# A change to a kernel

A Trainium2 kernel in raw Bass. Each change is traced through the code before it is run; then its result is given, and at the end why.

## The inputs

From the reference program:

~~~python
kernel_name = 'mk_conv_seq_d4_conv_nhwc256_r2_e030a0'
~~~

The reference program's inputs, by name, type and shape:

~~~text
x: float32 [4, 64, 128, 128]
L0_conv_w1: float32 [16, 64]
L0_conv_bn1_gamma: float32 [16]
L0_conv_bn1_beta: float32 [16]
L0_conv_bn1_mean: float32 [16]
L0_conv_bn1_var: float32 [16]
L0_conv_x_min: float32 [16, 4]
L0_conv_x_max: float32 [16, 4]
L0_conv_y_min: float32 [16, 4]
L0_conv_y_max: float32 [16, 4]
L0_conv_bn2_gamma: float32 [64]
L0_conv_bn2_beta: float32 [64]
L0_conv_bn2_mean: float32 [64]
L0_conv_bn2_var: float32 [64]
L1_conv_ln1_w: float32 [4, 64]
L1_conv_ln1_b: float32 [4, 64]
L1_conv_ln2_w: float32 [4, 64]
L1_conv_ln2_b: float32 [4, 64]
L1_conv_w1: float32 [4, 2, 64, 64]
L1_conv_w2: float32 [4, 2, 64, 64]
L1_conv_b1: float32 [4, 2, 64]
L1_conv_b2: float32 [4, 2, 64]
L1_conv_mlp_w1: float32 [4, 64, 256]
L1_conv_mlp_b1: float32 [4, 256]
L1_conv_mlp_w2: float32 [4, 256, 64]
L1_conv_mlp_b2: float32 [4, 64]
L2_conv_w1: float32 [16, 64]
L2_conv_bn1_gamma: float32 [16]
L2_conv_bn1_beta: float32 [16]
L2_conv_bn1_mean: float32 [16]
L2_conv_bn1_var: float32 [16]
L2_conv_x_min: float32 [16, 4]
L2_conv_x_max: float32 [16, 4]
L2_conv_y_min: float32 [16, 4]
L2_conv_y_max: float32 [16, 4]
L2_conv_bn2_gamma: float32 [64]
L2_conv_bn2_beta: float32 [64]
L2_conv_bn2_mean: float32 [64]
L2_conv_bn2_var: float32 [64]
L3_conv_w1: float32 [16, 64]
L3_conv_bn1_gamma: float32 [16]
L3_conv_bn1_beta: float32 [16]
L3_conv_bn1_mean: float32 [16]
L3_conv_bn1_var: float32 [16]
L3_conv_x_min: float32 [16, 4]
L3_conv_x_max: float32 [16, 4]
L3_conv_y_min: float32 [16, 4]
L3_conv_y_max: float32 [16, 4]
L3_conv_bn2_gamma: float32 [64]
L3_conv_bn2_beta: float32 [64]
L3_conv_bn2_mean: float32 [64]
L3_conv_bn2_var: float32 [64]
~~~

## The kernel

This version passes the check below. Parts that the changes do not touch are left out, as marked.

~~~python
from contextlib import ExitStack
import numpy as np
import concourse.bass as bass
from concourse import mybir
F32 = mybir.dt.float32
F16 = mybir.dt.float16
I32 = mybir.dt.int32
ALU = mybir.AluOpType
ACT = mybir.ActivationFunctionType
AX = mybir.AxisListType
P = 128
B, C = 4, 64
NB = 4
K = C // NB
HALF = P // 2
# ... lines 16 to 20 left out
BANK = 512
BN1_EPS, BN2_EPS, LN_EPS = 1e-5, 1e-3, 1e-5
# ... lines 23 to 39 left out
def chain(eng, sem, count, ins):
    count[0] += 1
    ins.then_inc(sem, 1)
    eng.wait_ge(sem, count[0])
def box_layer(nc, tag, const, w, turns, src, dst, zd, K_UNROLL=8):
    CH8 = HALF * P // BANK
    with ExitStack() as ctx:
        def sb(name, shape):
            return ctx.enter_context(nc.sbuf_tensor(f"{tag}_{name}", shape, F32))
        def psum(name):
            return ctx.enter_context(nc.psum_tensor(f"{tag}_{name}", [P, BANK], F32))
        def sem(name):
            return ctx.enter_context(nc.semaphore(f"{tag}_{name}"))
# ... lines 53 to 63 left out
        s_par, s_step, s_sqrt, s_var, s_w1 = (sem(x) for x in ("par", "step", "sqrt", "var", "w1"))
        s_act0 = sem("act0")
        s_x = [sem("x0"), sem("x1")]
        s_z_mm, s_z_dve, s_z_act = sem("z_mm"), sem("z_dve"), sem("z_act")
        s_z_out = [sem("z_out0"), sem("z_out1")]
        def bc(a):
            return a.partition_broadcast(P)
        with ExitStack() as zctx:
            xc = zctx.enter_context(nc.sbuf_tensor(f"{tag}_xc", [P, 2, HALF * P], F32))
            zs = zctx.enter_context(nc.sbuf_tensor(f"{tag}_zs", [2 * K, 2, HALF * P], F32))
            with nc.Block() as block:
                @block.sync
                def _(sp):
                    par = [(delta[:], const[DELTA]), (ident[:], const[IDENT])]
                    for ax, (hi, lo) in enumerate((("p_max", "p_min"), ("q_max", "q_min"))):
                        for m, n in enumerate((hi, lo)):
                            par.append((edges[:, ax, m, :], bc(w[n].rearrange("k n -> (k n)"))))
                    for i, n in enumerate(("bn2_gamma", "bn2_beta", "bn2_mean", "bn2_var")):
                        par.append((bn2[:, i, :], bc(w[n])))
                    for i, n in enumerate(("bn1_gamma", "bn1_var")):
                        par.append((bn1r[:, i, :], bc(w[n])))
                    for i, n in enumerate(("bn1_gamma", "bn1_beta", "bn1_mean", "bn1_var")):
                        for h in range(2):
                            par.append((bn1c[h * K:(h + 1) * K, i:i + 1], w[n].rearrange("(k a) -> k a", a=1)))
                    for h in range(2):
                        par.append((w1t[h * C:(h + 1) * C, :], w["w1"].rearrange("k c -> c k")))
                    assert len(par) == N_PAR
                    def load(b):
                        if b >= 2:
                            sp.wait_ge(s_z_mm, CH8 * (b - 1))
                        for h in range(2):
                            sp.dma_start(xc[h * C:(h + 1) * C, b % 2, :].rearrange("c (p q) -> c p q", q=P),
                                         src["half"](b, h)).then_inc(s_x[b % 2], 16)
# ... lines 97 to 104 left out
                def _(dve):
# ... lines 106 to 108 left out
                    V.tensor_scalar(t2[:, 0, :], bn2[:, 3, :], BN2_EPS, None, ALU.add)
                    V.tensor_scalar(inv1[:], bn1r[:, 1, :], BN1_EPS, None, ALU.add)
                    V.tensor_scalar(inv1c[:], bn1c[:, 3:4], BN1_EPS, None, ALU.add)
# ... lines 112 to 115 left out
                    chain(dve, s_step, n, V.reciprocal(inv1c[:], inv1c[:]))
                    V.tensor_tensor(t2[:, 0, :], t2[:, 0, :], bn2[:, 0, :], ALU.mult)
                    V.tensor_tensor(inv1[:], inv1[:], bn1r[:, 0, :], ALU.mult)
                    chain(dve, s_step, n, V.tensor_tensor(inv1c[:], inv1c[:], bn1c[:, 0:1], ALU.mult))
                    for h in range(2):
                        V.tensor_tensor(w1bd[h * C:(h + 1) * C, h * K:(h + 1) * K], w1t[h * C:(h + 1) * C, :],
                                        inv1[h * C:(h + 1) * C, :], ALU.mult).then_inc(s_w1, 1)
                    chain(dve, s_step, n, V.tensor_tensor(bias1[:, 0:1], inv1c[:], bn1c[:, 2:3], ALU.mult))
                    V.tensor_tensor(bias1[:, 1:2], bn1c[:, 1:2], bias1[:, 0:1], ALU.subtract).then_inc(s_w1, 1)
                    V.tensor_tensor(bias2[:], t2[:, 0, :], bn2[:, 2, :], ALU.mult)
                    V.tensor_tensor(t2[:, 1, :], edges[:, 0, 0, :], edges[:, 0, 1, :], ALU.subtract)
                    chain(dve, s_step, n, V.tensor_tensor(t2[:, 2, :], edges[:, 1, 0, :], edges[:, 1, 1, :],
                                                          ALU.subtract))
                    V.tensor_tensor(bias2[:], bn2[:, 1, :], bias2[:], ALU.subtract)
                    chain(dve, s_step, n, V.tensor_tensor(t2[:, 1, :], t2[:, 1, :], t2[:, 2, :], ALU.mult))
                    chain(dve, s_step, n, V.reciprocal(t2[:, 2, :], t2[:, 1, :]))
                    V.tensor_tensor(scale2[:], t2[:, 0, :], t2[:, 2, :], ALU.mult)
                    dve.wait_ge(s_w1, 3)
                    for b in range(B):
                        for j in range(0, CH8, 2):
# ... lines 136 to 139 left out
                            V.tensor_scalar(zs[:, b % 2, j * BANK:(j + 1) * BANK], banks[t % 4][0:2 * K, :],
                                            bias1[:, 1:2], None, ALU.add).then_inc(s_z_dve, 1)
                @block.scalar
                def _(act):
# ... lines 144 to 147 left out
                    for b in range(B):
                        for j in range(1, CH8, 2):
# ... lines 150 to 153 left out
                            nc.scalar.activation(zs[:, b % 2, j * BANK:(j + 1) * BANK], banks[t % 4][0:2 * K, :],
                                                 ACT.Identity, bias=bias1[:, 1:2]).then_inc(s_z_act, 1)
                @block.tensor
                def _(pe):
                    pe.wait_ge(s_w1, 3)
                    for b in range(B):
                        pe.wait_ge(s_x[b % 2], 32 * (b // 2 + 1))
                        for j in range(CH8):
# ... lines 162 to 164 left out
                            nc.tensor.matmul(banks[t % 4][0:2 * K, :], w1bd[:], xc[:, b % 2, j * BANK:(j + 1) * BANK],
                                             start=True, stop=True).then_inc(s_z_mm, 1)
                @block.gpsimd
                def _(pool):
# ... lines 169 to 185 left out
        s_ld = [sem("ld0"), sem("ld1")]
        s_raw, s_taps, s_clip = sem("raw"), sem("taps"), sem("clip")
        s_f1, s_h1, s_f2, s_pre, s_sum, s_relu = (sem(n) for n in ("f1", "h1", "f2", "pre", "sum", "relu"))
        s_out = [sem(f"out{i}") for i in range(4)]
        all_sems = s_ld + [s_raw, s_taps, s_clip, s_f1, s_h1, s_f2, s_pre, s_sum, s_relu] + s_out
        with nc.Fori(0, K // K_UNROLL) as kk:
            with nc.Block() as block:
                @block.sync
                def _(sp):
# ... lines 195 to 213 left out
                def _(pool):
                    for u in range(K_UNROLL):
# ... lines 216 to 219 left out
                        nc.gpsimd.tensor_tensor(raw[:, u % 2], delta[:, None, None, :].broadcast_to([P, 4, NB, P]),
                                                e[:, :, :, None].broadcast_to([P, 4, NB, P]), ALU.add
                                                ).then_inc(s_raw, 1)
                @block.vector
                def _(dve):
                    n = [0]
                    V = nc.vector
                    def make_taps(u):
# ... lines 228 to 230 left out
                        chain(dve, s_clip, n, V.tensor_scalar(raw[:, u % 2], raw[:, u % 2], 0.0, 1.0, ALU.max, ALU.min))
                        if u >= 2:
                            dve.wait_ge(s_f2, B * (u - 1))
                        chain(dve, s_clip, n, V.tensor_tensor(taps[:, u % 2].rearrange("p a n i -> p a (n i)"),
                                                              r[:, :, 0], r[:, :, 1], ALU.subtract))
                        V.tensor_tensor(taps[:, u % 2, 1], taps[:, u % 2, 1],
                                        scale2[:, bass.ds(k * NB, NB)][:, :, None].broadcast_to([P, NB, P]),
                                        ALU.mult).then_inc(s_taps, 1)
                    make_taps(0)
                    for s in range(STEPS):
# ... lines 241 to 247 left out
                        V.tensor_tensor(pre[:, s % 2], banks[2 + s % 2].rearrange("p (n i) -> p n i", n=NB),
                                        bias2[:, bass.ds(k * NB, NB)][:, :, None].broadcast_to([P, NB, P]),
                                        ALU.add).then_inc(s_pre, 1)
# ... lines 251 to 255 left out
                        V.scalar_tensor_tensor(out=summed[:, s % 2], in0=pre[:, s % 2], scalar=0.0, in1=res,
                                               op0=ALU.max, op1=ALU.add).then_inc(s_sum, 1)
                @block.scalar
                def _(act):
# ... lines 260 to 274 left out
                def _(pe):
# ... lines 276 to 287 left out
                        if s >= 2:
                            pe.wait_ge(s_sum, s - 1)
                        if turns:
                            for j in range(NB):
                                nc.tensor.transpose(banks[4 + s % 2][:, j * P:(j + 1) * P], x[:, u % 2, b, j, :],
                                                    ident[:])
                        pe.wait_ge(s_h1, s + 1)
                        for j in range(NB):
                            h, t = half1[:, s % 2, j, :], taps[:, u % 2, 1, j, :]
                            mm = nc.tensor.matmul(banks[2 + s % 2][:, j * P:(j + 1) * P], t if turns else h,
                                                  h if turns else t, start=True, stop=True)
                        mm.then_inc(s_f2, 1)
                    first(0)
                    for s in range(STEPS):
                        if s + 1 < STEPS:
                            first(s + 1)
                        second(s)
# ... lines 305 to 310 stand in the diff
GROUPS = C // 4
HB = 8
BLOCKS = P // HB
STRIP = 2
# ... lines 315 to 322 stand in the diff
def inverse_bank(i):
# ... lines 324 to 360 stand in the diff
            return ctx.enter_context(nc.sbuf_tensor(f"a_{name}", shape, dtype))
        def sem(name):
            s = ctx.enter_context(nc.semaphore(f"a_{name}"))
            sems.append(s)
            return s
        sems = []
        bank = [ctx.enter_context(nc.psum_tensor(f"a_bank{i}", [P, BANK], F32)) for i in range(8)]
        x = sb("x", [P, C, P])
        y = sb("y", [P, C, P])
        m1 = y
        m2 = sb("m2", [P, C, P])
# ... lines 372 to 377 stand in the diff
        o1 = sb("o1", [P, 2, BANK])
        o2 = sb("o2", [P, 2, 4, 2, C])
# ... lines 380 to 392 stand in the diff
        mix1_b, mix1_b0 = sb("mix1_b", [P, 1]), sb("mix1_b0", [P, 1])
        mix2_b = sb("mix2_b", [P, 2, C])
        ln1 = sb("ln1", [P, 2])
        ln2 = sb("ln2", [P, 2])
        up, up_s = sb("up", [P, HID]), sb("up_s", [P, HID])
        up_w = sb("up_w", [P, 2, HID], F16)
        ident16 = sb("ident16", [P, P], F16)
        up_b = sb("up_b", [P, 2 * HC])
        down = sb("down", [P, 2, HC, P])
        down_b = sb("down_b", [P, C])
# ... lines 403 to 409 stand in the diff
        s_fh, s_xf, s_mix1, s_o1, s_mix2, s_o2 = (sem(n) for n in ("fh", "xf", "mix1", "o1", "mix2", "o2"))
        s_mag, s_top, s_masked, s_m = sem("mag"), sem("top"), sem("masked"), sem("m")
        s_ih, s_iy = sem("ih"), [sem("iy_dve"), sem("iy_act")]
        s_iw, s_x = sem("iw"), sem("x")
        s_root, s_xc, s_high, s_low = sem("root"), sem("xc"), sem("high"), sem("low")
        s_y2, s_tr, s_yc, s_up, s_hid, s_down, s_delta, s_back, s_xb, s_res = (
            sem(n) for n in ("y2", "tr", "yc", "up", "hid", "down", "delta", "back", "xb", "res"))
        def four(a):
            return a.rearrange("p (a b) -> p a b", a=4)
        with nc.Block() as block:
            @block.sync
            def _(sp):
                for t, i in ((ident, IDENT), (dft_w, DFT_W), (cos, COS), (sin, SIN), (idft_w, IDFT_W), (centre, CENTRE)):
                    sp.dma_start(t[:], const[i]).then_inc(s_const, 16)
                sp.wait_ge(s_const, 16 * 6)
            @block.vector
            def _(dve):
                dve.wait_ge(s_const, 16 * 6)
                nc.vector.tensor_copy(ident16[:], ident[:])
                nc.vector.memset(down[:], 0.0).then_inc(s_zero, 1)
                dve.wait_ge(s_zero, 1)
        for q in (s_const, s_zero):
            nc.gpsimd.sem_clear(q)
        nc.all_engine_barrier()
        with nc.Fori(0, B) as b:
            with nc.Block() as block:
                parts = [slice(i * C // LOADS, (i + 1) * C // LOADS) for i in range(LOADS)]
                @block.sync
                def _(sp):
                    for i, cs in enumerate(parts):
                        sp.dma_start(x[:, cs, :], src[b][:, cs, :]).then_inc(s_part[i], 16)
                @block.scalar
# ... lines 442 to 448 stand in the diff
                    V = nc.vector
# ... lines 450 to 463 stand in the diff
                with nc.Block() as block:
                    @block.sync
                    def _(sp):
                        with nc.allow_non_contiguous_dma("small weights"):
                            loads = []
                            for t, n in ((mix1, "w1"), (mix2, "w2")):
                                for rows in range(2):
                                    for cols in range(2):
                                        loads.append((t[rows * C:(rows + 1) * C, cols * C:(cols + 1) * C],
                                                      w[n][l, (rows + cols) % 2]))
                            loads.append((mix1_b[:], w["b1"][l].rearrange("r (c a) -> (r c) a", a=1)))
                            loads.append((mix2_b[:].rearrange("p r c -> p (r c)"),
                                          w["b2"][l].rearrange("r c -> (r c)").partition_broadcast(P)))
                            for t, n in ((ln1, "ln1"), (ln2, "ln2")):
                                for i in range(2):
                                    loads.append((t[i * C:(i + 1) * C, 0:1],
                                                  w[n + "_w"][l].rearrange("(c a) -> c a", a=1)))
                                loads.append((t[0:C, 1:2], w[n + "_b"][l].rearrange("(c a) -> c a", a=1)))
                            for i in range(2):
                                loads.append((up[i * C:(i + 1) * C, :], w["mlp_w1"][l]))
                            loads.append((up_b[:, 0:HC], w["mlp_b1"][l].rearrange("(j p) -> p j", p=P)))
                            for i in range(2):
                                loads.append((down[:, i, :, i * C:(i + 1) * C],
                                              w["mlp_w2"][l].rearrange("(j p) c -> p j c", p=P)))
                            loads.append((down_b[:], w["mlp_b2"][l].partition_broadcast(P)))
                            assert len(loads) == N_WLOAD
                            for o, i in loads:
                                sp.dma_start(o, i).then_inc(s_w, 16)
                    @block.gpsimd
                    def _(pool):
# ... lines 494 to 511 stand in the diff
                        V = nc.vector
                        for i in range(GROUPS):
                            if i == GROUPS - 2:
                                dve.wait_ge(s_w, 16 * N_WLOAD)
                                V.tensor_scalar(mix2[C:P, 0:C], mix2[C:P, 0:C], -1.0, None, ALU.mult)
                                chain(dve, s_step, n, V.tensor_scalar(mix1[C:P, 0:C], mix1[C:P, 0:C], -1.0, None, ALU.mult))
                                V.tensor_scalar(mix1_s[:], mix1[:], ln1[:, 0:1], None, ALU.mult)
                                chain(dve, s_step, n, V.tensor_scalar(up_s[:], up[:], ln2[:, 0:1], W_SCALE, ALU.mult,
                                                                      ALU.mult))
                                chain(dve, s_step, n, V.tensor_copy(up_w[:, 0, :], up_s[:]))
                                V.tensor_tensor(up_w[:, 1, :], up_s[:], up_w[:, 0, :], ALU.subtract
                                                ).then_inc(s_wscaled, 1)
                            dve.wait_ge(s_fw, i + 1)
                            ps, cs = four(bank[i % 2][:]), slice(4 * i, 4 * i + 4)
                            V.tensor_copy(g[:, :, 0, cs], ps[:, :, 0:KW].rearrange("p c k -> p k c"))
                            V.tensor_copy(g[:, 1:KW - 1, 1, cs], ps[:, :, KW:P].rearrange("p c k -> p k c")
                                          ).then_inc(s_g_dve, 1)
                        dve.wait_ge(s_wfold, 1)
                        V.tensor_copy(mix1_fold[:], bank[7][:, 0:P])
                        V.scalar_tensor_tensor(out=mix1_b0[:], in0=bank[5][:, 0:1], scalar=float(P), in1=mix1_b[:],
                                               op0=ALU.mult, op1=ALU.add)
                        V.tensor_tensor(up_b[:, HC:2 * HC], bank[5][:, 1:1 + HC], up_b[:, 0:HC], ALU.add
                                        ).then_inc(s_wready, 1)
                        for t in range(N_CHUNK + 3):
# ... lines 536 to 542 left out
                            if 0 <= j < N_CHUNK:
# ... lines 544 to 548 left out
                                V.tensor_tensor(o2[:, j % 2, 0:k].rearrange("p k r c -> p k (r c)"),
                                                four(bank[6 + j % 2][:])[:, 0:k],
                                                mix2_b[:].rearrange("p r c -> p (r c)")[:, None, :
                                                ].broadcast_to([P, k, P]), ALU.add).then_inc(s_o2, 1)
                            j = t - 3
                            if 0 <= j < N_CHUNK:
                                k = chunk(j)
                                dve.wait_ge(s_mag, j + 1)
                                V.tensor_tensor(top[:, j % 2, 0:k], mag[:, j % 2, 0:k, 0], mag[:, j % 2, 0:k, 1],
                                                ALU.max).then_inc(s_top, 1)
                                dve.wait_ge(s_top, j + 1)
                                col = 4 * j
                                V.scalar_tensor_tensor(
                                    out=m1[:, :, col:col + k].rearrange("p c k -> p k c"),
                                    in0=top[:, j % 2, 0:k], scalar=THR, in1=o2[:, j % 2, 0:k, 0],
                                    op0=ALU.is_gt, op1=ALU.mult)
                                if j >= 2:
                                    dve.wait_ge(s_m, j - 1)
                                V.scalar_tensor_tensor(
                                    out=im[:, j % 2, 0:k], in0=top[:, j % 2, 0:k], scalar=THR,
                                    in1=o2[:, j % 2, 0:k, 1], op0=ALU.is_gt, op1=ALU.mult).then_inc(s_masked, 1)
                        for i in range(0, GROUPS, 2):
                            dve.wait_ge(s_ih, i + 1)
                            V.tensor_copy(iy[:, 4 * i:4 * i + 4, :], four(bank[0][:])).then_inc(s_iy[0], 1)
                        def first_residual(i):
                            xb = x[:, :, i * HB:(i + 1) * HB]
# ... lines 575 to 594 stand in the diff
                                            ALU.subtract).then_inc(s_low, 1)
                        def second_residual(i):
                            xb = x[:, :, i * HB:(i + 1) * HB].rearrange("p c (q k) -> p k q c", q=2)
                            dve.wait_ge(s_back, i + 1)
# ... lines 599 to 627 stand in the diff
                        for i in range(GROUPS):
                            act.wait_ge(s_g_dve, i + 1)
                            A(g[:, :, 2, 4 * i:4 * i + 4], g[:, :, 0, 4 * i:4 * i + 4], ACT.Copy, scale=-1.0
                              ).then_inc(s_g_act, 1)
                        act.wait_ge(s_wready, 1)
                        for t in range(1, N_CHUNK + 3):
                            j = t - 1
                            if j < N_CHUNK:
                                cols = chunk(j) * P
                                act.wait_ge(s_mix1, j + 1)
                                if j >= 2:
                                    act.wait_ge(s_mix2, j - 1)
                                first = 0
                                if j == 0:
                                    A(o1[:, 0, 0:1], bank[4][:, 0:1], ACT.Relu, bias=mix1_b0[:])
                                    first = 1
                                A(o1[:, j % 2, first:cols], bank[4 + j % 2][:, first:cols], ACT.Relu, bias=mix1_b[:]
                                  ).then_inc(s_o1, 1)
                            j = t - 2
                            if 0 <= j < N_CHUNK:
                                k = chunk(j)
                                act.wait_ge(s_o2, j + 1)
                                if j >= 2:
                                    act.wait_ge(s_top, j - 1)
                                A(mag[:, j % 2, 0:k], o2[:, j % 2, 0:k], ACT.Abs).then_inc(s_mag, 1)
                            j = t - 3
                            if 0 <= j < N_CHUNK:
                                k, col = chunk(j), 4 * j
                                act.wait_ge(s_masked, j + 1)
                                ins = A(m2[:, :, col:col + k].rearrange("p c k -> p k c"), im[:, j % 2, 0:k],
                                        ACT.Copy, scale=-1.0)
                                if j < N_CHUNK - 1:
                                    lo = 1 if j == 0 else 0
                                    to = slice(HALF + col + lo, HALF + col + 4)
                                    A(m1[:, :, to].rearrange("p c k -> p k c"), im[:, j % 2, lo:4], ACT.Copy)
                                    ins = A(m2[:, :, to], m1[:, :, col + lo:col + 4], ACT.Copy)
                                ins.then_inc(s_m, 1)
# ... lines 665 to 675 stand in the diff
                                act.wait_ge(s_up, 4 * (i - 1))
                            A(yc[:, i % 2, :], bank[2][:].bitcast(F16), ACT.Copy).then_inc(s_yc, 1)
                        def high_part(i):
                            act.wait_ge(s_y2, i + 1)
# ... lines 680 to 692 stand in the diff
                                    if i >= 2 and j == 0:
                                        act.wait_ge(s_down, i - 1)
                                    A(hidden[:, i % 2, j, :], bank[4 + j][:], ACT.Gelu, scale=1.0 / W_SCALE,
                                      bias=up_b[:, HC + j % HC:HC + j % HC + 1]).then_inc(s_hid, 1)
                            if i + 1 < BLOCKS:
# ... lines 698 to 712 stand in the diff
                        for i in range(GROUPS):
                            if i >= 2:
                                pe.wait_ge(s_g_dve, i - 1)
                            for c in range(4):
                                mm = M(bank[i % 2][:, c * P:(c + 1) * P], y[:, 4 * i + c, :], dft_w[:], start=True,
                                       stop=True)
                            mm.then_inc(s_fw, 1)
                        pe.wait_ge(s_wscaled, 1)
                        M(bank[7][:, 0:P], centre[:], mix1_s[:], start=True, stop=True)
                        M(bank[5][:, 0:1], mix1[0:C, :], ln1[0:C, 1:2], start=True, stop=True)
                        for j in range(HC):
                            mm = M(bank[5][:, 1 + j:2 + j], up[0:C, j * P:(j + 1) * P], ln2[0:C, 1:2], start=True,
                                   stop=True)
                        mm.then_inc(s_wfold, 1)
                        for i in range(N_CHUNK + 2):
                            if i < N_CHUNK:
                                if i == 0:
# ... lines 730 to 771 left out
                        def inverse(i):
                            if i >= 2:
                                pe.wait_ge(s_x, inverse_before(i) + 1)
                            M(bank[inverse_bank(i)][:], idft_w[:], iy[:, :, i * HB:(i + 1) * HB], start=True, stop=True
                              ).then_inc(s_iw, 1)
                        def turn(i):
# ... lines 778 to 780 left out
                            for h in range(HB):
# ... lines 782 to 784 left out
                        def mlp_up(i):
                            pe.wait_ge(s_yc, i + 1)
                            for j in range(4):
                                if i >= 1:
                                    pe.wait_ge(s_hid, 4 * (i - 1) + j + 1)
                                for part in range(2):
                                    mm = M(bank[4 + j][:], up_w[:, part, j % HC * P:(j % HC + 1) * P],
                                           yc[:, i % 2, j // HC * BANK:(j // HC + 1) * BANK], start=part == 0,
# ... lines 793 to 802 left out
                        def turn_back(i):
                            pe.wait_ge(s_delta, i + 1)
                            pe.wait_ge(s_x, AHEAD)
                            if i >= 1:
                                pe.wait_ge(s_res, i)
                            for k in range(HB // 2):
# ... lines 809 to 811 left out
                        for i in range(AHEAD):
                            inverse(i)
                        turn(0)
                        for i in range(BLOCKS + 2):
                            if i < BLOCKS:
                                mlp_up(i)
                            if 0 <= i - 2 < BLOCKS:
                                turn_back(i - 2)
                            if i + AHEAD < BLOCKS:
                                inverse(i + AHEAD)
                            if i + 1 < BLOCKS:
                                turn(i + 1)
                            if 0 <= i - 1 < BLOCKS:
# ... lines 825 to 828 left out
            with nc.Block() as block:
                @block.sync
                def _(sp):
# ... lines 832 to 841 left out
def build(nc, ins, out):
    const = ins["constants"]
    part = {t: {n: ins[f"{t}_{n}"] for n in names} for t, names in LAYER_INPUTS.items()}
    def scratch(name, shape):
        return nc.dram_tensor(name, shape, F32, kind="Internal").ap()
    turned = [scratch(f"turned{i}", [B, P, C, P]) for i in range(3)]
    z = [scratch(f"z{i}", [B, K, P, P]) for i in range(3)]
    x = ins["x"]
# ... lines 850 to 861 left out
def kernel(**inputs):
# ... lines 863 to 865 left out
    names = ["x"] + [f"{t}_{n}" for t, ns in LAYER_INPUTS.items() for n in ns]
    arrays = {n: np.ascontiguousarray(inputs[n]) for n in names}
    arrays["constants"] = constants()
    aps = {n: nc.dram_tensor(f"in_{n}", a.shape, mybir.dt.from_np(a.dtype), kind="ExternalInput").ap()
           for n, a in arrays.items()}
    out = nc.dram_tensor("out", (B, C, P, P), F32, kind="ExternalOutput").ap()
# ... lines 872 to 874 left out
~~~

## The check

Each version is built for the chip and then run in the instruction-level simulator with its race detector on. The run must end, and the outputs must be finite and agree with the reference within bounds. A version can fail by a data race, a semaphore race, a deadlock, NaN or inf, wrong values, a read of memory that it has not written, or a refusal by the build. The simulator fills memory that was never written with NaN and refuses most reads of bytes that still belong to an earlier tile.

## Change 1, to the kernel above

~~~diff
--- before.py
+++ after.py
@@ -305,6 +305,7 @@
             for q in all_sems:
                 nc.gpsimd.sem_clear(q)
             nc.all_engine_barrier()
+PAIRS = 10
 N_PAR = 2 + 4 + 4 + 2 + 8 + 2
 N_CHUNK = 17
 N_WLOAD = 22
@@ -315,8 +316,9 @@
 SH = HB * STRIP
 STRIPS = BLOCKS // STRIP
 LOADS = 4
-AHEAD = 2 * STRIP
+AHEAD = 3 * STRIP
 W_SCALE = 64.0
+ROOT_STEPS = 14
 RSQRT_GUESS = 0x5F3759DF
 def chunk(i):
     return 4 if i < N_CHUNK - 1 else 1
@@ -324,37 +326,40 @@
     return i % 2 if i < AHEAD else 0
 def inverse_before(i):
     return i - 2 if i <= AHEAD else i - 1
-def squares(kind, t):
-    order = [(1, u) for u in range(AHEAD // STRIP)]
-    for i in range(BLOCKS + 3):
-        if i + AHEAD < BLOCKS and i % 2 == 1:
-            order.append((1, (i + AHEAD) // STRIP))
-        if i >= 4 and i % 2 == 0:
-            order.append((2, i // 2 - 2))
-    return order.index((kind, t)) + 1
-def inverse_root(nc, dve, step, n, stat, hs):
+def root_step(nc, dve, step, n, view, j):
     V = nc.vector
-    total, total_sq, v, r, mean = (stat[:, i, hs] for i in range(5))
-    V.tensor_scalar(mean, total, 1.0 / C, None, ALU.mult)
-    chain(dve, step, n, V.scalar_tensor_tensor(out=v, in0=total, scalar=-1.0 / (C * C), in1=total,
-                                               op0=ALU.mult, op1=ALU.mult))
-    chain(dve, step, n, V.scalar_tensor_tensor(out=v, in0=total_sq, scalar=1.0 / C, in1=v, op0=ALU.mult, op1=ALU.add))
-    chain(dve, step, n, V.tensor_scalar(v, v, 0.0, LN_EPS, ALU.max, ALU.add))
-    chain(dve, step, n, V.tensor_scalar(r.bitcast(I32), v.bitcast(I32), 1, None, ALU.logical_shift_right))
-    chain(dve, step, n, V.tensor_scalar(r.bitcast(I32), r.bitcast(I32), -1.0, float(RSQRT_GUESS), ALU.mult, ALU.add))
-    for _ in range(3):
-        chain(dve, step, n, V.tensor_tensor(total, r, r, ALU.mult))
-        chain(dve, step, n, V.scalar_tensor_tensor(out=total, in0=total, scalar=-0.5, in1=v, op0=ALU.mult,
-                                                   op1=ALU.mult))
-        chain(dve, step, n, V.scalar_tensor_tensor(out=r, in0=total, scalar=1.5, in1=r, op0=ALU.add, op1=ALU.mult))
-def inverse_std(nc, dve, step, n, x, sq, stat, strip, s_squares, squares, s_read):
-    V = nc.vector
-    hs = slice(strip * SH, (strip + 1) * SH)
-    V.tensor_reduce(stat[:, 0, hs], x[:, :, hs].rearrange("p c h -> p h c"), AX.X, ALU.add)
-    dve.wait_ge(s_squares, squares)
-    chain(dve, s_read, [squares - 1], V.tensor_reduce(stat[:, 1, hs], sq[:].rearrange("p c h -> p h c"), AX.X, ALU.add))
-    inverse_root(nc, dve, step, n, stat, hs)
-    return n[0]
+    total, total_sq, v, r, mean = (view(q) for q in range(5))
+    if j:
+        dve.wait_ge(step, n[0])
+    if j == 0:
+        V.tensor_scalar(mean, total, 1.0 / C, None, ALU.mult)
+        ins = V.scalar_tensor_tensor(out=v, in0=total, scalar=-1.0 / (C * C), in1=total, op0=ALU.mult, op1=ALU.mult)
+    elif j == 1:
+        ins = V.scalar_tensor_tensor(out=v, in0=total_sq, scalar=1.0 / C, in1=v, op0=ALU.mult, op1=ALU.add)
+    elif j == 2:
+        ins = V.tensor_scalar(v, v, 0.0, LN_EPS, ALU.max, ALU.add)
+    elif j == 3:
+        ins = V.tensor_scalar(r.bitcast(I32), v.bitcast(I32), 1, None, ALU.logical_shift_right)
+    elif j == 4:
+        ins = V.tensor_scalar(r.bitcast(I32), r.bitcast(I32), -1.0, float(RSQRT_GUESS), ALU.mult, ALU.add)
+    elif j % 3 == 2:
+        ins = V.tensor_tensor(total, r, r, ALU.mult)
+    elif j % 3 == 0:
+        ins = V.scalar_tensor_tensor(out=total, in0=total, scalar=-0.5, in1=v, op0=ALU.mult, op1=ALU.mult)
+    else:
+        ins = V.scalar_tensor_tensor(out=r, in0=total, scalar=1.5, in1=r, op0=ALU.add, op1=ALU.mult)
+    n[0] += 1
+    return ins.then_inc(step, 1)
+def inverse_std(nc, dve, step, n, view):
+    for j in range(ROOT_STEPS):
+        root_step(nc, dve, step, n, view, j)
+    dve.wait_ge(step, n[0])
+def root_count(kind, t):
+    return (min(t + 1, 2) if t < 3 else t) if kind == 1 else t + 4
+def square_count(kind, t):
+    if kind == 2:
+        return t + 2
+    return {0: 1, 1: 1, 2: 2}.get(t, t)
 def afno_layers(nc, const, w, src, dst):
     with ExitStack() as ctx:
         def sb(name, shape, dtype=F32):
@@ -372,6 +377,7 @@
         m2_flat = m2[:].rearrange("p c h -> p (c h)")
         hidden = m2_flat[:, 0:8 * BANK].rearrange("p (r i n) -> p r i n", r=2, i=4)
         delta = m2_flat[:, 8 * BANK:10 * BANK].rearrange("p (r n) -> p r n", r=2)
+        sq = m2_flat[:, 10 * BANK:10 * BANK + 2 * C * SH].rearrange("p (k c h) -> p k c h", k=2, c=C)
         g = sb("g", [P, KW, 3, C])
         iy = g[:].rearrange("p k r c -> p (k r c)")[:, 0:C * P].rearrange("p (c h) -> p c h", c=C)
         xf = sb("xf", [P, 2, BANK])
@@ -380,13 +386,13 @@
         mag = sb("mag", [P, 2, 4, 2, C])
         top = sb("top", [P, 2, 4, C])
         im = sb("im", [P, 2, 4, C])
-        sq = sb("sq", [P, C, SH])
         xc = sb("xc", [P, 2, C, HB])
         y2 = sb("y2", [P, 2, HB, C])
         y2s = sb("y2s", [P, 2, HB, 2, C], F16)
         yc = sb("yc", [P, 2, HB * P], F16)
         sums = sb("sums", [P, 2, P, LOADS])
-        stat = sb("stat", [P, 5, P])
+        whole = sb("whole", [P, 5, P])
+        stat = sb("stat", [P, 5, 3, 2, SH])
         ident, dft_w, cos, sin, idft_w, centre = (sb(n, [P, P]) for n in
                                                   ("ident", "dft_w", "cos", "sin", "idft_w", "centre"))
         mix1, mix1_s, mix1_fold, mix2 = (sb(n, [P, P]) for n in ("mix1", "mix1_s", "mix1_fold", "mix2"))
@@ -403,7 +409,7 @@
         s_const, s_w, s_store, s_sums = sem("const"), sem("w"), sem("store"), sem("sums")
         s_part = [sem(f"part{i}") for i in range(LOADS)]
         s_step = sem("step")
-        s_sq, s_sq_read, s_y = sem("sq"), sem("sq_read"), sem("y")
+        s_sq, s_sq_read, s_y = [sem("sq0"), sem("sq1")], [sem("sq_read0"), sem("sq_read1")], sem("y")
         s_wscaled, s_wfold, s_wready = sem("wscaled"), sem("wfold"), sem("wready")
         s_zero = sem("zero")
         s_fw, s_g_dve, s_g_act = sem("fw"), sem("g_dve"), sem("g_act")
@@ -442,7 +448,7 @@
                 def _(act):
                     for i, cs in enumerate(parts):
                         act.wait_ge(s_part[i], 16)
-                        nc.scalar.activation(y[:, cs, :], x[:, cs, :], ACT.Square).then_inc(s_sq, 1)
+                        nc.scalar.activation(y[:, cs, :], x[:, cs, :], ACT.Square).then_inc(s_sq[0], 1)
                 @block.vector
                 def _(dve):
                     n = [0]
@@ -450,14 +456,14 @@
                     for i, cs in enumerate(parts):
                         dve.wait_ge(s_part[i], 16)
                         V.tensor_reduce(sums[:, 0, :, i], x[:, cs, :].rearrange("p c h -> p h c"), AX.X, ALU.add)
-                        dve.wait_ge(s_sq, i + 1)
+                        dve.wait_ge(s_sq[0], i + 1)
                         V.tensor_reduce(sums[:, 1, :, i], y[:, cs, :].rearrange("p c h -> p h c"), AX.X, ALU.add
                                         ).then_inc(s_sums, 1)
                     dve.wait_ge(s_sums, LOADS)
-                    chain(dve, s_step, n, V.tensor_reduce(stat[:, 0:2, :], sums[:], AX.X, ALU.add))
-                    inverse_root(nc, dve, s_step, n, stat, slice(0, P))
-                    nc.vector.tensor_tensor(y[:], x[:], stat[:, 3, None, :].broadcast_to([P, C, P]), ALU.mult)
-            for q in (*s_part, s_sq, s_sums, s_step):
+                    chain(dve, s_step, n, V.tensor_reduce(whole[:, 0:2, :], sums[:], AX.X, ALU.add))
+                    inverse_std(nc, dve, s_step, n, lambda q: whole[:, q, :])
+                    V.tensor_tensor(y[:], x[:], whole[:, 3, None, :].broadcast_to([P, C, P]), ALU.mult)
+            for q in (*s_part, s_sq[0], s_sums, s_step):
                 nc.gpsimd.sem_clear(q)
             nc.all_engine_barrier()
             with nc.Fori(0, L) as l:
@@ -494,18 +500,32 @@
                         nc.gpsimd.memset(g[:, 0, 1, :], 0.0)
                         nc.gpsimd.memset(g[:, KW - 1, 1, :], 0.0).then_inc(s_zero, 1)
                         pool.wait_ge(s_w, 16 * N_WLOAD)
-                        for i in range(BLOCKS):
-                            hs = slice(i * HB, (i + 1) * HB)
-                            pool.wait_ge(s_root, i // STRIP + 1)
+                        def centre_block(i):
+                            hs, t = slice(i * HB, (i + 1) * HB), i // STRIP
+                            pool.wait_ge(s_root, root_count(1, t))
                             if i >= 2:
                                 pool.wait_ge(s_y2, i - 1)
-                            nc.gpsimd.tensor_tensor(xc[:, i % 2], x[:, :, hs],
-                                                    stat[:, 4, None, hs].broadcast_to([P, C, HB]), ALU.subtract
-                                                    ).then_inc(s_xc, 1)
+                            mean = stat[:, 4, t % 3, 0, i % STRIP * HB:(i % STRIP + 1) * HB]
+                            nc.gpsimd.tensor_tensor(xc[:, i % 2], x[:, :, hs], mean[:, None, :].broadcast_to([P, C, HB]),
+                                                    ALU.subtract).then_inc(s_xc, 1)
                             pool.wait_ge(s_xc, i + 1)
                             nc.gpsimd.tensor_tensor(x[:, :, hs], x[:, :, hs],
                                                     down_b[:, :, None].broadcast_to([P, C, HB]), ALU.add
                                                     ).then_inc(s_xb, 1)
+                        def next_y(t):
+                            hs = slice(t * SH, (t + 1) * SH)
+                            pool.wait_ge(s_root, root_count(2, t))
+                            nc.gpsimd.tensor_tensor(y[:, :, hs], x[:, :, hs],
+                                                    stat[:, 3, (t + 1) % 3, 1, :][:, None, :].broadcast_to([P, C, SH]),
+                                                    ALU.mult).then_inc(s_y, 1)
+                        for i in range(3):
+                            centre_block(i)
+                        for p in range(PAIRS):
+                            for i in (2 * p + 3, 2 * p + 4):
+                                if i < BLOCKS:
+                                    centre_block(i)
+                            if 3 <= p < STRIPS + 2:
+                                next_y(p - 3)
                     @block.vector
                     def _(dve):
                         n = [0]
@@ -575,20 +595,15 @@
                             dve.wait_ge(s_iw, i + 1)
                             V.tensor_tensor(xb, bank[inverse_bank(i)].rearrange("p (c h) -> p c h", h=HB), xb,
                                             ALU.add).then_inc(s_x, 1)
-                            if i % STRIP == STRIP - 1:
-                                dve.wait_ge(s_x, i + 1)
-                                t = i // STRIP
-                                inverse_std(nc, dve, s_step, n, x, sq, stat, t, s_sq, squares(1, t), s_sq_read)
-                                dve.sem_inc(s_root, 1)
                         def normalise(i):
-                            hs = slice(i * HB, (i + 1) * HB)
+                            t = i // STRIP
                             dve.wait_ge(s_xc, i + 1)
                             if i >= 2:
                                 dve.wait_ge(s_high, i - 1)
                                 dve.wait_ge(s_low, i - 1)
+                            r = stat[:, 3, t % 3, 0, i % STRIP * HB:(i % STRIP + 1) * HB]
                             V.tensor_tensor(y2[:, i % 2].rearrange("p h c -> p c h"), xc[:, i % 2],
-                                            stat[:, 3, None, hs].broadcast_to([P, C, HB]), ALU.mult
-                                            ).then_inc(s_y2, 1)
+                                            r[:, None, :].broadcast_to([P, C, HB]), ALU.mult).then_inc(s_y2, 1)
                         def low_part(i):
                             dve.wait_ge(s_high, i + 1)
                             V.tensor_tensor(y2s[:, i % 2, :, 1, :], y2[:, i % 2], y2s[:, i % 2, :, 0, :],
@@ -599,29 +614,71 @@
                             dve.wait_ge(s_xb, i + 1)
                             V.tensor_tensor(xb, bank[1].rearrange("p (k q c) -> p k q c", q=2, c=C), xb, ALU.add
                                             ).then_inc(s_res, 1)
-                        def next_normalise(t):
-                            hs = slice(t * SH, (t + 1) * SH)
-                            dve.wait_ge(s_res, (t + 1) * STRIP)
-                            inverse_std(nc, dve, s_step, n, x, sq, stat, t, s_sq, squares(2, t), s_sq_read)
-                            V.tensor_tensor(y[:, :, hs], x[:, :, hs], stat[:, 3, None, hs].broadcast_to([P, C, SH]),
-                                            ALU.mult).then_inc(s_y, 1)
-                        for i in range(AHEAD):
-                            if i == STRIP:
-                                normalise(0)
-                                normalise(1)
-                                low_part(0)
+                        def sum_up(kind, t, slot):
+                            dve.wait_ge((s_x, s_res)[kind - 1], (t + 1) * STRIP)
+                            if kind == 2 and t >= 3:
+                                dve.wait_ge(s_y, t - 2)
+                            V.tensor_reduce(stat[:, 0, slot, kind - 1], x[:, :, t * SH:(t + 1) * SH].rearrange(
+                                "p c h -> p h c"), AX.X, ALU.add)
+                        def sum_squares(kind, t, slot, buffer):
+                            dve.wait_ge(s_sq[buffer], square_count(kind, t))
+                            V.tensor_reduce(stat[:, 1, slot, kind - 1], sq[:, buffer].rearrange("p c h -> p h c"), AX.X,
+                                            ALU.add).then_inc(s_sq_read[buffer], 1)
+                            dve.wait_ge(s_sq_read[buffer], square_count(kind, t))
+                        first_residual(0)
+                        first_residual(1)
+                        sum_up(1, 0, 0)
+                        sum_squares(1, 0, 0, 0)
+                        inverse_std(nc, dve, s_step, n, lambda q: stat[:, q, 0, 0, :])
+                        dve.sem_inc(s_root, 1)
+                        for i in range(STRIP, AHEAD):
                             first_residual(i)
-                        for i in range(BLOCKS + 3):
-                            if i + 2 < BLOCKS:
-                                normalise(i + 2)
-                            if i + 1 < BLOCKS:
-                                low_part(i + 1)
-                            if 0 <= i - 2 < BLOCKS:
-                                second_residual(i - 2)
-                            if i + AHEAD < BLOCKS:
-                                first_residual(i + AHEAD)
-                            if i >= 4 and i % 2 == 0:
-                                next_normalise(i // 2 - 2)
+                        normalise(0)
+                        sum_up(1, 1, 1)
+                        normalise(1)
+                        low_part(0)
+                        sum_up(1, 2, 2)
+                        sum_squares(1, 1, 1, 1)
+                        sum_squares(1, 2, 2, 0)
+                        inverse_std(nc, dve, s_step, n, lambda q: stat[:, q, 1:3, 0, :])
+                        dve.sem_inc(s_root, 1)
+                        for p in range(PAIRS):
+                            mine = [(kind, t) for kind, t in ((1, p + 2), (2, p - 2)) if p and 0 <= t < STRIPS]
+                            slot = (p + 2) % 3
+                            kinds = slice(mine[0][0] - 1, mine[-1][0]) if mine else None
+                            def root(lo, hi):
+                                for j in range(lo, hi):
+                                    if mine:
+                                        root_step(nc, dve, s_step, n, lambda q: stat[:, q, slot, kinds, :], j)
+                            for odd in range(2):
+                                i = 2 * p + odd
+                                if i + 2 < BLOCKS:
+                                    normalise(i + 2)
+                                if odd:
+                                    root(5, 7)
+                                if i + 1 < BLOCKS:
+                                    low_part(i + 1)
+                                if odd:
+                                    root(7, 9)
+                                else:
+                                    for kind, t in mine:
+                                        sum_squares(kind, t, slot, kind - 1)
+                                    root(0, 1)
+                                if 0 <= i - 2 < BLOCKS:
+                                    second_residual(i - 2)
+                                root(9, 11) if odd else root(1, 3)
+                                if i + AHEAD < BLOCKS:
+                                    first_residual(i + AHEAD)
+                                root(11, ROOT_STEPS) if odd else root(3, 5)
+                            if mine:
+                                dve.wait_ge(s_step, n[0])
+                                dve.sem_inc(s_root, 1)
+                            for kind, t in ((1, p + 3), (2, p - 1)):
+                                if 0 <= t < STRIPS:
+                                    sum_up(kind, t, (p + 3) % 3)
+                        hs = slice((STRIPS - 1) * SH, P)
+                        V.tensor_tensor(y[:, :, hs], x[:, :, hs], stat[:, 3, STRIPS % 3, 1, :][:, None, :].broadcast_to(
+                            [P, C, SH]), ALU.mult)
                     @block.scalar
                     def _(act):
                         A = nc.scalar.activation
@@ -665,11 +722,11 @@
                         for i in range(1, GROUPS, 2):
                             act.wait_ge(s_ih, i + 1)
                             A(iy[:, 4 * i:4 * i + 4, :], four(bank[1][:]), ACT.Copy).then_inc(s_iy[1], 1)
-                        def square(kind, t):
+                        def square(kind, t, buffer):
                             act.wait_ge((s_x, s_res)[kind - 1], (t + 1) * STRIP)
-                            if squares(kind, t) > 1:
-                                act.wait_ge(s_sq_read, squares(kind, t) - 1)
-                            A(sq[:], x[:, :, t * SH:(t + 1) * SH], ACT.Square).then_inc(s_sq, 1)
+                            if square_count(kind, t) > 1:
+                                act.wait_ge(s_sq_read[buffer], square_count(kind, t) - 1)
+                            A(sq[:, buffer], x[:, :, t * SH:(t + 1) * SH], ACT.Square).then_inc(s_sq[buffer], 1)
                         def transposed(i):
                             act.wait_ge(s_tr, i + 1)
                             if i >= 2:
@@ -680,13 +737,13 @@
                             if i >= 2:
                                 act.wait_ge(s_tr, i - 1)
                             A(y2s[:, i % 2, :, 0, :], y2[:, i % 2], ACT.Copy).then_inc(s_high, 1)
-                        square(1, 0)
+                        square(1, 0, 0)
+                        square(1, 1, 1)
+                        square(1, 2, 0)
                         high_part(0)
                         high_part(1)
-                        for t in range(1, AHEAD // STRIP):
-                            square(1, t)
                         transposed(0)
-                        for i in range(BLOCKS + 3):
+                        for i in range(2 * PAIRS):
                             if i < BLOCKS:
                                 for j in range(4):
                                     act.wait_ge(s_up, 4 * i + j + 1)
@@ -698,15 +755,15 @@
                                 transposed(i + 1)
                             if i + 2 < BLOCKS:
                                 high_part(i + 2)
-                            if i + AHEAD < BLOCKS and i % 2 == 1:
-                                square(1, (i + AHEAD) // STRIP)
-                            if i >= 4 and i % 2 == 0:
-                                square(2, i // 2 - 2)
                             if 0 <= i - 1 < BLOCKS:
                                 act.wait_ge(s_down, i)
                                 if i >= 3:
                                     act.wait_ge(s_back, i - 2)
                                 A(delta[:, (i - 1) % 2, :], bank[3][:], ACT.Copy).then_inc(s_delta, 1)
+                            if i % 2:
+                                for kind, t in ((1, i // 2 + 3), (2, i // 2 - 1)):
+                                    if 0 <= t < STRIPS:
+                                        square(kind, t, kind - 1)
                     @block.tensor
                     def _(pe):
                         M = nc.tensor.matmul
~~~

### Trace

**Step 1. Hunks in order.**
- PAIRS = 10, ROOT_STEPS = 14; AHEAD goes from 4 to 6, with HB = 8, BLOCKS = 16, SH = 16, STRIPS = 8.
- `inverse_root` becomes `root_step(j)`; `root_count` and `square_count` replace `squares`.
- `sq` moves into `m2_flat` with two buffers. `stat` becomes [P,5,3,2,16]; `whole` is new.
- `s_sq` and `s_sq_read` become pairs. The prologue uses `s_sq[0]` and `whole`.
- GpSimd: `centre_block` uses stat slot t%3, and `next_y` writes y.
- DVE: the root steps are interleaved over ten pairs, with `sum_up` and `sum_squares`.
- ACT: `square` takes a buffer, and the loop has 20 trips.

**Step 2. Space and the alias.** Hidden takes elements 0..4095 and delta 4096..5119. `sq` takes 5120..7167 of 8192, so nothing overlaps. SBUF loses 4096 bytes (`sq`) and 640 (`stat`, 2560 to 1920) and gains 2560 (`whole`), so it shrinks. Can ACT write `sq` while PE still reads m2? `square(1, 0, 0)` waits for s_x >= 2, which follows s_iw, which follows PE's inverse matmuls. The Trainium skill's TensorE page says matmuls complete in program order, so the earlier m2 matmuls have ended. The alias is safe.

**Step 3. PSUM with AHEAD = 6.** Blocks 0..5 alternate banks 0 and 1. inverse(6) uses bank 0, `inverse_before` gives 4, and s_x >= 5 covers its last reader. inverse(7) uses bank 0 and waits for s_x >= 7. `turn_back` uses bank 1 only after s_x >= 6, so blocks 1, 3 and 5 have been consumed. The waits of inverse(0) and inverse(1) are left out and not altered.

**Step 4. The root arithmetic.** Even trips run j = 0, 1..2, 3..4; odd trips run 5..6, 7..8, 9..10, 11..13. That is fourteen steps, and 5..13 is three Newton rounds: j%3 of 2, 0, 1 maps to square, -0.5·v, 1.5·r. Each step with j > 0 first waits for `step` at n[0], and n[0] rises with each increment. Step 0 has no wait, but it reads totals closed by the `sum_squares` wait on s_sq_read. `sum_up` itself has no increment; it precedes that reduce on the strict FIFO VectorE, so the later completion covers it. An explicit wait on s_step precedes each `sem_inc(s_root, 1)`.

**Step 5. Square counts.** Buffer 0 receives (1,0), (1,2), (1,3).. with counts 1, 2, 3..; `square_count(1, t)` gives 1, 2, 3. Buffer 1 receives (1,1), (2,0), (2,1).. with counts 1, 2, 3..; `square_count` gives 1, then t+2. ACT waits for count-1 reads before overwriting. The prologue's `s_sq[0]` increments are cleared before the layer loop. Every threshold agrees.

**Step 6. Root counts.** The first root gives 1; the joint root for strips 1 and 2 gives 2. `mine` is empty at p=0. After p=1 it is 3, and after p it is p+2. Kind 1 has t = p+2, so count t; kind 2 has t = p-2, so count t+4. At p=9 the count is 11. Both match `root_count`. GpSimd's last `next_y(6)` needs 10.

**Step 7. Slots.** sum_up at the end of p uses (p+3)%3, and the root at p+1 uses the same value. Kind 1 strip t therefore sits in t%3, which `centre_block` and `normalise` read. Kind 2 strip t sits in (t+4)%3 = (t+1)%3, as `next_y` reads. The final DVE multiply reads 8%3 = 2, and the root at p=9 has slot 11%3 = 2. `kinds` is 0:1 at p=1, 0:2 at p=2..5, 1:2 at p=6..9, so no unwritten half is read. The views are [P,1 or 2,16] on both sides.

**Step 8. Can a root overwrite statistics still in use?** At pair p the kind 1 root overwrites the slot of strip p-1, whose blocks are 2p-2 and 2p-1. Before it, `normalise(2p+2)` waits for s_xc >= 2p+3, so GpSimd has read those means; DVE has passed their normalises. For kind 2, `sum_up` with t >= 3 waits for s_y >= t-2, meaning next_y(t-3) is done. At t=7 this is s_y >= 5, covering strip 4 in slot 2. Both halves are protected.

**Step 9. x in place.** GpSimd adds `down_b` to strip t only after root_count(1,t). That root follows DVE's reduce and ACT's square through s_sq. At the end of p, sum_up(1,p+3) needs s_x >= 2p+8, and `first_residual(2p+7)` supplies it in the odd trip. sum_up(2,p-1) needs s_res >= 2p, supplied by second_residual(2p-1). `next_y` reads x after the kind 2 root. Its y strips 0..6 are disjoint from DVE's strip 7, and the old m1 readers on PE finished before s_iw. No conflict appears.

**Step 10. Does the startup stall?** DVE does residuals 0 and 1, then needs ACT's square(1,0): ACT's first instruction of this part. The root reaches 1 and GpSimd centres 0 and 1. ACT's square(1,2,0) wants s_x >= 6 and s_sq_read[0] >= 1; DVE supplies both before low_part(0), which wants high_part(0). Then s_root 2 releases block 2. It moves.

**Step 11. Middle and last trips.** At i=1, ACT's square(1,3,0) wants s_x >= 8. DVE's first_residual(7) wants inverse(7), which PE issues at i=1 after mlp_up(1), and that waits for ACT's transposed(1) at i=0. DVE's low_part(2) precedes that residual, so turn(2) is fed. At i=3, square(2,0,1) wants s_res >= 2; turn_back(1) needs delta(1), made by ACT at i=2. At pair 4 the wait s_y >= 1 needs GpSimd past centre_block(10), whose root 5 came at the end of p=3 and whose s_y2 >= 9 came from normalise(8) at p=3. In general, centre_block(2p+2) needs root p+1, available before p. At the end, ACT i=17 squares (2,7), second_residual(15) runs at DVE i=17, and p=9 finishes the root. No circular wait is found.

**Step 12. Removed and unseen parts.** DVE no longer increments s_y; GpSimd does so seven times, and the largest printed wait is 5. The last y write has no increment, but the block ends after it. Any s_y reader in the left-out lines cannot be judged. GpSimd's new operands are all SBUF, so its lack of PSUM access is respected.

**Step 13. Weighing.** No fault follows from the printed lines. The riskiest new access is the reused stat slot that GpSimd's `next_y` reads; `dve.wait_ge(s_y, t - 2)` closes it, and `normalise`'s s_xc wait closes the mean row. The forecast is that the version passes.

Verdict before the run: it passes the check (chance of passing: 88 in 100).

### Result

The version passed the check.

## Why change 1 passed

A near version was refused by the build:

~~~text
AssertionError: ran out of SBUF while allocating tensor a_down (dt.float32[128, 2, 2, 128]); need 2048B, have 1872B (base=227472, top=229344)
  line 929, in kernel: build(nc, aps, out)
  line 914, in build: afno_layers(nc, const, part["L1_conv"], turned[0], turned[1])
  line 407, in afno_layers: down = sb("down", [P, 2, HC, P])
  line 366, in sb: return ctx.enter_context(nc.sbuf_tensor(f"a_{name}", shape, dtype))
~~~

From that version to this one:

~~~diff
--- before.py
+++ after.py
@@ -378,4 +378,5 @@
         hidden = m2_flat[:, 0:8 * BANK].rearrange("p (r i n) -> p r i n", r=2, i=4)
         delta = m2_flat[:, 8 * BANK:10 * BANK].rearrange("p (r n) -> p r n", r=2)
+        sq = m2_flat[:, 10 * BANK:10 * BANK + 2 * C * SH].rearrange("p (k c h) -> p k c h", k=2, c=C)
         g = sb("g", [P, KW, 3, C])
         iy = g[:].rearrange("p k r c -> p (k r c)")[:, 0:C * P].rearrange("p (c h) -> p c h", c=C)
@@ -386,5 +387,4 @@
         top = sb("top", [P, 2, 4, C])
         im = sb("im", [P, 2, 4, C])
-        sq = sb("sq", [P, 2, C, SH])
         xc = sb("xc", [P, 2, C, HB])
         y2 = sb("y2", [P, 2, HB, C])
@@ -617,6 +617,6 @@
                         def sum_up(kind, t, slot):
                             dve.wait_ge((s_x, s_res)[kind - 1], (t + 1) * STRIP)
-                            if kind == 1 and t >= 3 and t - 5 >= 0 or kind == 2 and t >= 2:
-                                dve.wait_ge(s_y, t - 4 if kind == 1 else t)
+                            if kind == 2 and t >= 3:
+                                dve.wait_ge(s_y, t - 2)
                             V.tensor_reduce(stat[:, 0, slot, kind - 1], x[:, :, t * SH:(t + 1) * SH].rearrange(
                                 "p c h -> p h c"), AX.X, ALU.add)
~~~

The version could most easily have broken on space. Two square buffers need 2·64·16·4 = 8192 bytes per partition. The near version gave them their own `sq = sb("sq", [P, 2, C, SH])`, 6016 bytes more than the original kernel once `whole` (+2560) and `stat` (-640) are counted. Its build stopped at `a_down`: 2048 B needed, 1872 B left, 176 short, with `down_b` still to come.

The passing version makes `sq` a view, `m2_flat[:, 10 * BANK:10 * BANK + 2 * C * SH]`, elements 5120..7167 of 8192. That is beyond `hidden` (0..4095) and `delta` (4096..5119), and the total falls 2176 bytes below the original. The rule, that allocations must fit under top=229344, comes from the message.

The view is safe only if earlier use of `m2` has ended. `square` waits on `s_x`, which follows `s_iw` on the in-order matmuls of TensorE, a skill page fact. The `m2` readers are in left-out lines.

The near version also differed in the `s_y` wait of `sum_up`. The build stopped before that code, so its effect is not run. In the passing version `dve.wait_ge(s_y, t - 2)` orders `next_y(t - 3)` before the `stat` slot is reused.

The trace in hindsight. The forecast was right. Step 2 decided it: it placed `sq` at 5120..7167 and found from its terms that SBUF shrinks (they sum to 2176 bytes), the point on which the near version was refused. Steps 5 to 8 closed the counts and the slots.

Step 2 assumed the `m2` readers, which are left out. Step 3 left the waits before inverse(0) and inverse(1) open, and step 12 any unseen reader of `s_y`. The pass settles these doubts for the simulator only; a run on a chip is not run.

To carry over. When a buffer is doubled in a kernel whose SBUF is nearly full, add up the bytes per partition. If it is instead laid over an idle tensor, check its range against the other views and which semaphore follows the last reader of the old contents.
